# A change to a kernel

A Trainium2 kernel in raw Bass. Each change is traced through the code before it is run; then its result is given, and at the end why.

## The inputs

From the reference program:

~~~python
kernel_name = 'mk_adaln_attn_ffn_d1_seqx_r8_6647e6'
~~~

The reference program's inputs, by name, type and shape:

~~~text
x: float32 [4, 256, 128]
fside_Bx1x1024x16_0: float32 [4, 1, 128, 16]
cond_1024: float32 [4, 128]
L0_cond_W: float32 [128, 128]
L0_cond_fc_bias: float32 [128]
L0_attn_Wq: float32 [128, 1024]
L0_attn_Wkv: float32 [128, 2048]
L0_attn_Wo: float32 [1024, 128]
L0_attn_bo: float32 [128]
L0_attn_rel_emb: float32 [129, 64]
L0_cond2_W_z: float32 [128, 128]
L0_cond2_U_z: float32 [128, 128]
L0_cond2_C_z: float32 [128, 128]
L0_cond2_b_z: float32 [128]
L0_cond2_W_r: float32 [128, 128]
L0_cond2_U_r: float32 [128, 128]
L0_cond2_C_r: float32 [128, 128]
L0_cond2_b_r: float32 [128]
L0_cond2_W: float32 [128, 128]
L0_cond2_U: float32 [128, 128]
L0_cond2_C: float32 [128, 128]
L0_cond2_b: float32 [128]
L0_ffn_gate_w: float32 [8, 128]
L0_ffn_w_gate: float32 [8, 64, 128]
L0_ffn_w_up: float32 [8, 64, 128]
L0_ffn_w_down: float32 [8, 128, 64]
~~~

## The kernel

This version passes the check below. Parts that the changes do not touch are left out, as marked.

~~~python
from contextlib import ExitStack
import concourse.bass as bass
from concourse import mybir
F32 = mybir.dt.float32
F16 = mybir.dt.float16
BF16 = mybir.dt.bfloat16
U32 = mybir.dt.uint32
ALU = mybir.AluOpType
ACT = mybir.ActivationFunctionType
AX_X = mybir.AxisListType.X
B, T, D = 4, 256, 128
RANK = 16
HEADS, DH = 16, 64
PAIRS = HEADS // 2
INNER = HEADS * DH
POS = 64
CH = 64
NCH = T // CH
GROUPS = NCH * B
RW = 2 * T - 1
EW = T + CH - 1
SCALE = DH ** -0.5
# ... lines 23 to 29 stand in the diff
          w_z, u_z, c_z, b_z, w_r, u_r, c_r, b_r, w_c, u_c, c_c, b_c,
          gate_w, w_gate, w_up, w_down, out):
    with ExitStack() as ctx:
        def sb(name, shape, dt=F32):
            return ctx.enter_context(nc.sbuf_tensor(name, shape, dt))
        def sem(name):
            return ctx.enter_context(nc.semaphore(name))
        bank = [ctx.enter_context(nc.psum_tensor(f"bank{i}", [128, 512], F32)) for i in range(8)]
        skew = nc.dram_tensor("skew", (PAIRS, 128, EW), F32, kind="Internal").ap()
        ident = sb("ident", [128, 128])
        flip = sb("flip", [128, 128])
        ones4 = sb("ones4", [128, 4])
        x_nat = sb("x_nat", [128, B * T // 128, D])
        f_nat = sb("f_nat", [128, B, RANK])
        cond_nat = sb("cond_nat", [B, D])
        w_nat = sb("w_nat", [128, D])
        rel_nat = sb("rel_nat", [128, 2, DH])
        rel_end = sb("rel_end", [128, 2])
        cols = sb("cols", [128, 5])
        wq_sb = sb("wq_sb", [128, INNER])
        wkv_sb = sb("wkv_sb", [128, 2 * INNER])
        wo_sb = sb("wo_sb", [128, PAIRS, D])
        wx = sb("wx", [128, 3, D])
        wu = sb("wu", [128, 3, D])
        wc = sb("wc", [128, 3, D])
        gate_nat = sb("gate_nat", [EXPERTS, D])
        ffn_nat = sb("ffn_nat", [128, 3, 512])
        xT = sb("xT", [128, B * T])
        wT = sb("wT", [128, D])
# ... lines 59 to 61 left out
        mix = sb("mix", [128, B, D])
        yT = sb("yT", [128, B * T])
        kT = sb("kT", [128, B, PAIRS, T])
        qT = sb("qT", [128, NCH, B, PAIRS, CH])
        v_sb = sb("v_sb", [128, B, PAIRS, 2, 128])
        rext = sb("rext", [128, RW + 1])
        vbias = sb("vbias", [128, 3, B])
        ffnT = sb("ffnT", [128, 3, 512])
        gateT = sb("gateT", [128, EXPERTS])
        qa = sb("qa", [128, 2, 128])
        qb = sb("qb", [128, 2, 128])
        e_sb = sb("e_sb", [128, 4, EW])
        pos = sb("pos", [128, PAIRS, T])
        s_sb = sb("s_sb", [128, 2, T])
        p_sb = sb("p_sb", [128, 2, T])
        pt_sb = sb("pt_sb", [128, 2, T])
        nmax = sb("nmax", [128, PAIRS])
        rsum = sb("rsum", [128, PAIRS])
        rinv = sb("rinv", [128, PAIRS])
        o_sb = sb("o_sb", [128, PAIRS, DH])
        oT = sb("oT", [128, PAIRS, CH])
# ... lines 83 to 91 stand in the diff
        xs = sb("xs", [128, B, STEPS_TILE])
        lg = sb("lg", [128, EXPERTS])
        top = sb("top", [128, 8])
        idx = sb("idx", [128, 8], U32)
        idxf = sb("idxf", [128, 1])
        rw = sb("rw", [128, 1])
        rw2 = sb("rw2", [128, 1])
        pad = sb("pad", [128, 4])
        hist_pad = sb("hist_pad", [128, 1])
# ... lines 101 to 107 left out
        y_out = sb("y_out", [128, D])
        ld = {n: sem(f"ld_{n}") for n in ("x", "cond", "rel", "w", "att", "gru", "ffn")}
        consts = sem("consts")
        setup_pe = sem("setup_pe")
        setup_act = sem("setup_act")
        setup_dve = sem("setup_dve")
        dve_self = sem("dve_self")
        kqv_pe, kqv_act, kqv_dve = sem("kqv_pe"), sem("kqv_act"), sem("kqv_dve")
        qa_ready, qb_ready = sem("qa_ready"), sem("qb_ready")
        qr_done, e_ready = sem("qr_done"), sem("e_ready")
        e_stored = [sem(f"e_stored{u}") for u in range(PAIRS)]
        pos_in = [sem(f"pos_in{u}") for u in range(PAIRS)]
        qk_done, s_ready, p_ready = sem("qk_done"), sem("s_ready"), sem("p_ready")
        t_done, pt_ready, pv_done, o_ready = sem("t_done"), sem("pt_ready"), sem("pv_done"), sem("o_ready")
        rinv_ready = sem("rinv_ready")
# ... lines 123 to 134 stand in the diff
                                                      sem("y_done"), sem("y_ok"))
        act_free = sem("act_free")
# ... lines 137 to 142 stand in the diff
                return copy(kT[:, 2 * s:2 * s + 2, a, :], src[:, :].rearrange("p (b n) -> p b n", b=2))
            if kind == "q":
                return copy(qT[:, :, 2 * s:2 * s + 2, a, :], src[:, :].rearrange("p (b c n) -> p c b n", b=2, c=NCH))
            return copy(v_sb[:, a // 2, 4 * s:4 * s + 4, a % 2, :], src[:, :].rearrange("p (h d) -> p h d", h=4))
        @block.sync
        def _(sp):
            sp.dma_start(x_nat[:, :, :], x.rearrange("b (a p) d -> p (b a) d", p=128)).then_inc(ld["x"], 16)
            sp.dma_start(f_nat[:, :, :], side.rearrange("b a p r -> p (b a) r")).then_inc(ld["cond"], 16)
            sp.dma_start(cond_nat[:, :], cond).then_inc(ld["cond"], 16)
            sp.dma_start(w_nat[:, :], w_cond).then_inc(ld["cond"], 16)
            for k, vec in enumerate((fc_bias, bo, b_r, b_z, b_c)):
                sp.dma_start(cols[:, k:k + 1], col(vec)).then_inc(ld["cond"], 16)
            for e in range(2):
                sp.dma_start(rel_nat[:, e, :], rel[0:128, :]).then_inc(ld["rel"], 16)
                sp.dma_start(rel_end[e * DH:(e + 1) * DH, 0:1], rel[2 * POS:2 * POS + 1, :].rearrange("a d -> d a")).then_inc(ld["rel"], 16)
                sp.dma_start(rel_end[e * DH:(e + 1) * DH, 1:2], rel[0:1, :].rearrange("a d -> d a")).then_inc(ld["rel"], 16)
            def skew_unit(g, u):
                sp.wait_ge(e_ready, g * PAIRS + u + 1)
                sp.dma_start(skew[u], e_sb[:, u % 4, :]).then_inc(e_stored[u], 16)
            def unskew_unit(g, u):
                sp.wait_ge(e_stored[u], g * 16 + 16)
                for e in range(2):
                    src = skew[u, e * CH:(e + 1) * CH, :].copy()
                    src = bass.AP(tensor=src.tensor, offset=src.offset + CH - 1, ap=[[EW - 1, CH], [1, T]])
                    sp.dma_start(pos[e * CH:(e + 1) * CH, u, :], src).then_inc(pos_in[u], 16)
# ... lines 168 to 174 left out
            with sp.Fori(0, GROUPS - 1) as i:
                skew_group(i + 1)
            with sp.Fori(0, B * T // TOK) as i:
                row = sp.snap(i * STEPS_TILE)
                sp.wait_ge(y_ok, i + 1)
                for b in range(B):
                    sp.dma_start(out[b, bass.ds(row, STEPS_TILE), :],
                                 y_out[b * STEPS_TILE:(b + 1) * STEPS_TILE, :]).then_inc(stored, 16)
            sp.wait_ge(stored, 16 * B * B * T // TOK)
        @block.gpsimd
        def _(pool):
            pool.memset(ident[:, :], 0.0).then_inc(consts, 1)
            pool.memset(flip[:, :], 0.0).then_inc(consts, 1)
            pool.memset(qa[:, :, :], 0.0).then_inc(consts, 1)
            pool.memset(qb[:, :, :], 0.0).then_inc(consts, 1)
            for e in range(EXPERTS):
                pool.memset(iota[:, e:e + 1], float(e))
            pool.memset(rext[:, :], 0.0).then_inc(consts, 1)
            pool.memset(hist_pad[:, :], 0.0).then_inc(hist_ok, 2)
            pool.wait_ge(consts, 5)
            pool.affine_select(out=ident[:, :], in_=ident[:, :], compare_op=ALU.not_equal, fill=1.0,
# ... lines 196 to 198 left out
            def stage(dst, ready, used, g, u, first):
                n = g * PAIRS + u
                if not (first and u < 2):
                    pool.wait_ge(used, n - 1)
                for e in range(2):
                    h = slice(e * DH, (e + 1) * DH)
                    ins = pool.tensor_copy(dst[h, u % 2, e * CH:(e + 1) * CH], qT2[h, bass.ds(n * CH, CH)])
                ins.then_inc(ready, 1)
            qT2 = qT[:, :, :, :, :].rearrange("p c b h n -> p (c b h n)")
            pool.wait_ge(kqv_act, KQV_ACT)
            pool.wait_ge(kqv_dve, KQV_DVE)
            for u in range(PAIRS):
                stage(qa, qa_ready, qr_done, 0, u, True)
            def both(i, u):
                stage(qa, qa_ready, qr_done, i + 1, u, False)
# ... lines 214 to 229 stand in the diff
            pe.wait_ge(consts, 7)
            pe.wait_ge(ld["x"], 16)
            for s in range(2):
                for k in range(4):
                    ins = pe.transpose(bank[s][:, k * 128:(k + 1) * 128], x_nat[:, s * 4 + k, :], ident[:, :])
                ins.then_inc(setup_pe, 1)
            pe.wait_ge(ld["cond"], 128)
            pe.transpose(bank[2][:, 0:128], w_nat[:, :], ident[:, :])
            pe.transpose(bank[2][:, 128:128 + B], cond_nat[:, :], ident[0:B, 0:B]).then_inc(setup_pe, 1)
            for b in range(B):
                ins = pe.transpose(bank[3][0:RANK, b * 128:(b + 1) * 128], f_nat[:, b, :], ident[:, :])
            ins.then_inc(setup_pe, 1)
# ... lines 242 to 244 left out
            for b in range(B):
                ins = mm(bank[5][:, b * 128:(b + 1) * 128], fT[:, b, :], fT[:, b, :], start=True, stop=True)
            ins.then_inc(setup_pe, 1)
            pe.wait_ge(setup_dve, 5)
            pe.wait_ge(setup_act, 3)
            for b in range(B):
                mm(bank[7 - b][:, 0:T], mix[:, b, :], xT[:, b * T:(b + 1) * T],
                   start=True, stop=True).then_inc(setup_pe, 1)
            pe.wait_ge(ld["ffn"], 64)
            for j in range(3):
                for k in range(4):
                    ins = pe.transpose(bank[j][:, k * 128:(k + 1) * 128], ffn_nat[:, j, k * 128:(k + 1) * 128], ident[:, :])
                ins.then_inc(setup_pe, 1)
            pe.wait_ge(ld["gru"], 144)
            pe.transpose(bank[3][:, 0:EXPERTS], gate_nat[:, :], ident[0:EXPERTS, 0:EXPERTS])
            for k in range(3):
                ins = mm(bank[3][:, 16 + 4 * k:20 + 4 * k], wc[:, k, :], condT[:, :], start=True, stop=True)
            ins.then_inc(setup_pe, 1)
# ... lines 263 to 266 left out
            for n, (kind, a, s) in enumerate(KQV):
                if n >= 8:
                    pe.wait_ge(*((kqv_act, n // 2 - 3) if n % 2 == 0 else (kqv_dve, (n - 1) // 2 - 3)))
                half = slice(s * 512, (s + 1) * 512)
                if kind == "k":
                    ins = mm(bank[n % 8][:, :], wkv_sb[:, a * 128:(a + 1) * 128], yT[:, half], start=True, stop=True)
                elif kind == "q":
                    ins = mm(bank[n % 8][:, :], wq_sb[:, a * 128:(a + 1) * 128], yT[:, half], start=True, stop=True)
                else:
                    ins = mm(bank[n % 8][:, :], yT[:, a * 128:(a + 1) * 128], wkv_sb[:, INNER + s * 512:INNER + (s + 1) * 512],
                             start=True, stop=True)
# ... lines 278 to 321 stand in the diff
                        if ahead:
                            positions(g + 1, u, False)
                        scores(g, u, first)
                    if 1 <= u <= PAIRS:
                        transpose_p(g, u - 1, first)
                    if u >= 2:
# ... lines 328 to 377 stand in the diff
                pe.wait_ge(hs_ok, i + 1)
                if not first:
                    pe.wait_ge(fdve, i * FD)
                mm(bank[3][:, 0:EXPERTS], hflat, gateT[:, :], start=True, stop=True).then_inc(lg_done, 1)
                mm(bank[4][:, :], hflat, ffnT[:, 0, :], start=True, stop=True).then_inc(gu_done, 1)
                mm(bank[5][:, :], hflat, ffnT[:, 1, :], start=True, stop=True).then_inc(gu_done, 1)
                mm(bank[6][:, 0:D], xs[:, :, :].rearrange("p b t -> p (b t)"), ident[:, :], start=True, stop=False)
                pe.wait_ge(fdve, i * FD + FD - 1)
                for k in range(4):
                    ins = pe.transpose(bank[7][:, k * 128:(k + 1) * 128],
                                       act_h[:, 2 * k:2 * k + 2, :].rearrange("p e n -> p (e n)"), ident[:, :])
                ins.then_inc(at_done, 1)
                pe.wait_ge(aT_ok, i + 1)
                for k in range(4):
                    ins = mm(bank[6][:, 0:D], aT[:, k, :], ffnT[:, 2, k * 128:(k + 1) * 128], start=False, stop=(k == 3))
                ins.then_inc(y_done, 1)
            tile(0, True)
            with pe.Fori(1, B * T // TOK) as i:
                tile(i, False)
        @block.scalar
        def _(act):
            act.dma_start(wkv_sb[:, :], wkv).then_inc(ld["att"], 16)
            act.dma_start(wq_sb[:, :], wq).then_inc(ld["att"], 16)
            act.dma_start(wo_sb[:, :, :], wo.rearrange("(u p) d -> p u d", p=128)).then_inc(ld["att"], 16)
            for k, (w_, u_, c_) in enumerate(((w_r, u_r, c_r), (w_z, u_z, c_z), (w_c, u_c, c_c))):
                act.dma_start(wx[:, k, :], w_).then_inc(ld["gru"], 16)
# ... lines 404 to 406 left out
            for j, w_ in enumerate((w_gate, w_up)):
# ... lines 408 to 411 left out
            cp = lambda o, i: act.activation(o, i, ACT.Copy)
            act.wait_ge(setup_pe, 3)
            cp(wT[:, :], bank[2][:, 0:128]).then_inc(setup_act, 1)
            act.wait_ge(setup_pe, 4)
            cp(fT[:, :, :].rearrange("p b n -> p (b n)"), bank[3][0:RANK, :]).then_inc(setup_act, 1)
            act.wait_ge(setup_pe, 5)
            cp(rext[:, T - POS:T + POS], bank[4][:, 0:128]).then_inc(setup_act, 1)
            act.wait_ge(setup_dve, 3)
            for b in range(B):
                act.wait_ge(setup_pe, 7 + b)
                act.activation(yT[:, b * T:(b + 1) * T], bank[7 - b][:, 0:T], ACT.Gelu,
                               bias=ybias[:, b:b + 1]).then_inc(setup_act, 1)
            for j in range(3):
                act.wait_ge(setup_pe, 11 + j)
                cp(ffnT[:, j, :], bank[j][:, :]).then_inc(setup_act, 1)
            for n, item in enumerate(KQV):
# ... lines 428 to 439 stand in the diff
                if not (first and u < 2):
# ... lines 441 to 452 stand in the diff
                    if ahead:
                        move_e(g + 1, u, False)
                project(g)
# ... lines 456 to 482 stand in the diff
                act.wait_ge(fdve, i * FD + 7)
                act.activation(th[:, :, :], gm[:, :, :], ACT.Tanh, scale=0.5).then_inc(th_ok, 1)
                act.wait_ge(at_done, i + 1)
                cp(aT[:, :, :].rearrange("p a n -> p (a n)"), bank[7][:, :]).then_inc(aT_ok, 1)
            tile(0, True)
            with act.Fori(1, B * T // TOK) as i:
                tile(i, False)
        @block.vector
        def _(dve):
            cp = dve.tensor_copy
            count = [0]
            def link(ins):
                count[0] += 1
                ins.then_inc(dve_self, 1)
                dve.wait_ge(dve_self, count[0])
            dve.wait_ge(setup_pe, 1)
            cp(xT[:, 0:512], bank[0][:, :]).then_inc(setup_dve, 1)
            dve.wait_ge(setup_pe, 3)
            cp(xT[:, 512:1024], bank[1][:, :])
            dve.wait_ge(setup_act, 1)
            cp(condT[:, :], bank[2][:, 128:128 + B]).then_inc(setup_dve, 1)
            dve.wait_ge(setup_dve, 2)
            dve.tensor_scalar(ybias[:, :], condT[:, :], cols[:, 0:1], None, ALU.add).then_inc(setup_dve, 1)
            dve.wait_ge(setup_pe, 6)
            dve.wait_ge(setup_act, 1)
            for b in range(B):
                ins = dve.scalar_tensor_tensor(mix[:, b, :], bank[5][:, b * 128:(b + 1) * 128], 1.0 / (D * RANK), wT[:, :],
                                               ALU.mult, ALU.add)
            ins.then_inc(setup_dve, 2)
            dve.wait_ge(consts, 5)
            dve.tensor_scalar(rext[:, 0:T - POS], rext[:, 0:T - POS], rel_end[:, 0:1], None, ALU.add).then_inc(setup_dve, 1)
            dve.tensor_scalar(rext[:, T + POS:RW], rext[:, T + POS:RW], rel_end[:, 1:2], None, ALU.add).then_inc(setup_dve, 1)
            dve.wait_ge(setup_pe, 14)
            cp(gateT[:, :], bank[3][:, 0:EXPERTS]).then_inc(setup_dve, 1)
            for k in range(3):
                dve.tensor_scalar(vbias[:, k, :], bank[3][:, 16 + 4 * k:20 + 4 * k], cols[:, 2 + k:3 + k], None,
                                  ALU.add).then_inc(setup_dve, 1)
            for n, item in enumerate(KQV):
                if n % 2 == 1:
                    dve.wait_ge(kqv_pe, n + 1)
                    kqv_out(item, bank[n % 8], cp).then_inc(kqv_dve, 1)
            for k in range(3):
                link(cp(parts[:, k, 0, :], wu[:, k, :]))
                link(dve.tensor_tensor(up32[:, :], wu[:, k, :], parts[:, k, 0, :], ALU.subtract))
# ... lines 527 to 552 stand in the diff
                if u == 0 and not first:
# ... lines 554 to 562 stand in the diff
                        scores(g, u, first)
                    if 1 <= u <= PAIRS:
# ... lines 565 to 613 stand in the diff
                    n[0] += 1
                    ins.then_inc(fdve, 1)
                    if wait:
                        dve.wait_ge(fdve, i * FD + n[0])
                dve.wait_ge(lg_done, i + 1)
                step(cp(lg[:, :], bank[3][:, 0:EXPERTS]))
                dve.memset(pad[:, 2:3], 0.0)
                step(dve.max(top[:, :], lg[:, :]))
                dve.memset(pad[:, 3:4], 0.0)
                step(dve.max_index(idx[:, :], top[:, :], lg[:, :]))
                step(cp(idxf[:, :], idx[:, 0:1]))
                dve.wait_ge(rwt_ok, i + 1)
                step(dve.tensor_scalar(rw2[:, :], rw[:, :], 0.5, 0.5, ALU.mult, ALU.add))
                step(dve.tensor_scalar(mask[:, :], iota[:, :], idxf[:, :], rw2[:, :], ALU.is_equal, ALU.mult))
                dve.wait_ge(gu_done, 2 * i + 2)
                m3 = mask[:, :].unsqueeze(2).broadcast_to([128, EXPERTS, HID])
                pre = lambda k: bank[k][:, :].rearrange("p (e n) -> p e n", e=EXPERTS)
                step(dve.tensor_tensor(gm[:, :, :], pre(4), m3, ALU.mult))
                step(dve.tensor_tensor(um[:, :, :], pre(5), m3, ALU.mult))
                dve.wait_ge(th_ok, i + 1)
                step(dve.scalar_tensor_tensor(sg[:, :, :], th[:, :, :], 1.0, gm[:, :, :], ALU.add, ALU.mult))
                step(dve.scalar_tensor_tensor(act_h[:, :, :], sg[:, :, :], 0.5, um[:, :, :], ALU.mult, ALU.mult))
                assert n[0] == FD - 1
                dve.wait_ge(y_done, i + 1)
                if not first:
                    dve.wait_ge(stored, i * 16 * B)
                ins = cp(y_out[:, :], bank[6][:, 0:D])
                step(ins)
# ... lines 642 to 644 left out
            with dve.Fori(1, B * T // TOK) as i:
                tile(i, False)
KQV = [("q", a, s) for a in range(PAIRS) for s in range(2)] + [("k", a, s) for a in range(PAIRS) for s in range(2)] \
    + [("v", a, s) for a in range(B * T // 128) for s in range(2)]
# ... lines 649 to 657 left out
def kernel(**inputs):
# ... lines 659 to 664 left out
    for name in _INS:
        a = _np.ascontiguousarray(inputs[name])
        arrays[f"in_{name}"] = a
        args.append(nc.dram_tensor(f"in_{name}", a.shape, _mybir.dt.from_np(a.dtype), kind="ExternalInput").ap())
    out = nc.dram_tensor("out", (B, T, D), _mybir.dt.float32, kind="ExternalOutput").ap()
# ... lines 670 to 672 left out
~~~

## The check

Each version is built for the chip and then run in the instruction-level simulator with its race detector on. The run must end, and the outputs must be finite and agree with the reference within bounds. A version can fail by a data race, a semaphore race, a deadlock, NaN or inf, wrong values, a read of memory that it has not written, or a refusal by the build. The simulator fills memory that was never written with NaN and refuses most reads of bytes that still belong to an earlier tile.

## Change 1, to the kernel above

~~~diff
--- before.py
+++ after.py
@@ -23,7 +23,10 @@
 EXPERTS, HID = 8, 64
 LOWEST = 3.0e38
 SPLIT = 4096.0
-UNROLL = 8
+PERIOD = 16
+BLOCK = PERIOD // 2
+EARLY = 5
+OVERLAP = GROUPS - EARLY
 TOK = 128
 STEPS_TILE = TOK // B
 def build(nc, x, side, cond, w_cond, fc_bias, wq, wkv, wo, bo, rel,
@@ -83,9 +86,10 @@
         x1T = sb("x1T", [128, T, B])
         up32 = sb("up32", [128, D])
         parts = sb("parts", [128, 3, 3, D], BF16)
-        uw = sb("uw", [128, 3, 2, 2, 3, D], BF16)
+        uw = sb("uw", [128, 3, 2, 3, D], BF16)
+        trz = sb("trz", [128, 2, 2, B])
         st = {n: sb(n, [128, 2, B], dt) for n, dt in (
-            ("tr", F32), ("tz", F32), ("hh", F32), ("d", F32), ("d8", F32), ("q1", F16), ("q8", F32), ("q2", F16),
+            ("hh", F32), ("d8", F32), ("q1", F16), ("q8", F32), ("q2", F16),
             ("b1", F16), ("b8", F32), ("b2", F16), ("z8", F32), ("g1", F16), ("g8", F32), ("g2", F16))}
         hist = x_nat[:, :, :].rearrange("p a d -> p (a d)").rearrange("p (t b) -> p t b", b=B)
         hs = sb("hs", [128, B, STEPS_TILE])
@@ -123,12 +127,12 @@
         ot_done, oT_ready, wo_done, x1_ready = sem("ot_done"), sem("oT_ready"), sem("wo_done"), sem("x1_ready")
         u_self = sem("u_self")
         gru_init = sem("gru_init")
-        xp_done = sem("xp_done")
-        r_pre, z_pre, c_pre = sem("r_pre"), sem("z_pre"), sem("c_pre")
-        tr_ok, tz_ok, hh_ok = sem("tr_ok"), sem("tz_ok"), sem("hh_ok")
+        bits_set, seed_ok = sem("bits_set"), sem("seed_ok")
+        rz_pre, c_pre = sem("rz_pre"), sem("c_pre")
+        trz_ok, hh_ok = sem("trz_ok"), sem("hh_ok")
         q1_ok, q8_ok, q2_ok = sem("q1_ok"), sem("q8_ok"), sem("q2_ok")
         b1_ok, b8_ok, b2_ok, z8_ok = sem("b1_ok"), sem("b8_ok"), sem("b2_ok"), sem("z8_ok")
-        g1_ok, g8_ok, g2_ok, d8_ok, d_ok = sem("g1_ok"), sem("g8_ok"), sem("g2_ok"), sem("d8_ok"), sem("d_ok")
+        g1_ok, g8_ok, g2_ok, d8_ok = sem("g1_ok"), sem("g8_ok"), sem("g2_ok"), sem("d8_ok")
         hist_ok = sem("hist_ok")
         hs_ok, lg_done, gu_done, th_ok = sem("hs_ok"), sem("lg_done"), sem("gu_done"), sem("th_ok")
         rwt_ok, fdve, at_done, aT_ok, y_done, y_ok = (sem("rwt_ok"), sem("fdve"), sem("at_done"), sem("aT_ok"),
@@ -137,6 +141,30 @@
         stored = sem("stored")
         block = ctx.enter_context(nc.Block())
         col = lambda v: v.rearrange("(p a) -> p a", a=1)
+        def due(k, lag):
+            for back in range(2):
+                if (k + PERIOD * back - lag) % 2 == 0 and 0 <= k + PERIOD * back - lag < PERIOD:
+                    return (k + PERIOD * back - lag) // 2, back
+            return None
+        def periods(engine, body):
+            body(0, ((True, True), (False, False)), False)
+            with engine.Fori(1, OVERLAP - 1) as i:
+                body(i, ((True, True), (True, True)), False)
+            body(OVERLAP - 1, ((True, False), (True, True)), False)
+            body(OVERLAP, ((False, False), (True, False)), False)
+            with engine.Fori(OVERLAP + 1, T // PERIOD - 1) as i:
+                body(i, ((False, False), (False, False)), False)
+            body(T // PERIOD - 1, ((False, False), (False, False)), True)
+        def e_bank(u, beside):
+            return bank[3] if beside else bank[u % 2]
+        def s_bank(u, beside):
+            return bank[4] if beside else bank[2 + u % 2]
+        def o_bank(u, beside):
+            return bank[6 + u % 2] if beside else bank[4 + u % 2]
+        def rz_cols(k):
+            return bank[k // BLOCK][:, (k % BLOCK) * 2 * B:(k % BLOCK + 1) * 2 * B]
+        def c_cols(k):
+            return bank[2][:, k * B:(k + 1) * B]
         def kqv_out(item, src, copy):
             kind, a, s = item
             if kind == "k":
@@ -214,16 +242,28 @@
             for u in range(PAIRS):
                 both(0, u)
                 stage(qb, qb_ready, qk_done, 0, u, True)
-            with pool.Fori(1, GROUPS - 1) as i:
+            with pool.Fori(1, EARLY) as i:
                 for u in range(PAIRS):
                     both(i, u)
                     stage(qb, qb_ready, qk_done, i, u, False)
-            for u in range(PAIRS):
-                stage(qb, qb_ready, qk_done, GROUPS - 1, u, False)
-            with pool.Fori(0, T // UNROLL) as i:
-                for k in range(UNROLL):
-                    pool.wait_ge(d_ok, i * UNROLL + k + 2)
-                    pool.tensor_copy(hist[:, bass.ds(i * UNROLL + k, 1), :], st["d"][:, k % 2:k % 2 + 1, :]).then_inc(hist_ok, 1)
+            stage(qb, qb_ready, qk_done, EARLY, 0, False)
+            stage(qa, qa_ready, qr_done, EARLY + 1, 0, False)
+            def period(i, qa_units, qb_units):
+                for k in range(PERIOD):
+                    if k % 2:
+                        u, g = k // 2 + 1, i + EARLY
+                        if u < qb_units:
+                            stage(qb, qb_ready, qk_done, g, u, False)
+                        if u < qa_units:
+                            stage(qa, qa_ready, qr_done, g + 1, u, False)
+                    pool.wait_ge(d8_ok, i * PERIOD + k + 2)
+                    pool.tensor_copy(hist[:, bass.ds(i * PERIOD + k, 1), :], st["d8"][:, k % 2:k % 2 + 1, :]).then_inc(hist_ok, 1)
+            with pool.Fori(0, OVERLAP - 2) as i:
+                period(i, PAIRS + 1, PAIRS + 1)
+            period(OVERLAP - 2, PAIRS, PAIRS + 1)
+            period(OVERLAP - 1, 0, PAIRS)
+            with pool.Fori(OVERLAP, T // PERIOD) as i:
+                period(i, 0, 0)
         @block.tensor
         def _(pe):
             mm = pe.matmul
@@ -278,44 +318,56 @@
                 ins.then_inc(kqv_pe, 1)
             kT2 = kT[:, :, :, :].rearrange("p b h n -> p (b h n)")
             v2 = v_sb[:, :, :, :, :].rearrange("p b h r d -> p (b h r d)")
-            def positions(g, u, first):
-                n = g * PAIRS + u
-                pe.wait_ge(qa_ready, n + 1)
-                if not (first and u < 2):
-                    pe.wait_ge(e_ready, n - 1)
-                mm(bank[u % 2][:, 0:EW], qa[:, u % 2, :], rext[:, bass.ds(T - CH - (g // B) * CH, EW)],
-                   start=True, stop=True).then_inc(qr_done, 1)
-            def scores(g, u, first):
+            def positions(g, u, first, beside=False, half=None):
+                n = g * PAIRS + u
+                w, at = (EW, 0) if half is None else (EW - EW // 2, 0) if half == 0 else (EW // 2, EW - EW // 2)
+                if half != 1:
+                    pe.wait_ge(qa_ready, n + 1)
+                    if beside:
+                        pe.wait_ge(e_ready, n)
+                    elif not (first and u < 2):
+                        pe.wait_ge(e_ready, n - 1)
+                ins = mm(e_bank(u, beside)[:, at:at + w], qa[:, u % 2, :], rext[:, bass.ds(T - CH - (g // B) * CH + at, w)],
+                         start=True, stop=True)
+                if half != 0:
+                    ins.then_inc(qr_done, 1)
+            def scores(g, u, first, beside=False):
                 n = g * PAIRS + u
                 pe.wait_ge(qb_ready, n + 1)
-                if not (first and u < 2):
+                if beside:
+                    pe.wait_ge(s_ready, n)
+                elif not (first and u < 2):
                     pe.wait_ge(s_ready, n - 1)
-                mm(bank[2 + u % 2][:, 0:T], qb[:, u % 2, :], kT2[:, bass.ds(((g % B) * PAIRS + u) * T, T)],
+                mm(s_bank(u, beside)[:, 0:T], qb[:, u % 2, :], kT2[:, bass.ds(((g % B) * PAIRS + u) * T, T)],
                    start=True, stop=True).then_inc(qk_done, 1)
-            def transpose_p(g, u, first):
+            def transpose_p(g, u, first, beside=False):
                 n = g * PAIRS + u
                 pe.wait_ge(p_ready, n + 1)
                 if not (first and u < 2):
                     pe.wait_ge(o_ready, n - 1)
                 for r in range(2):
-                    ins = pe.transpose(bank[4 + u % 2][:, r * 128:(r + 1) * 128], p_sb[:, u % 2, r * 128:(r + 1) * 128], ident[:, :])
+                    ins = pe.transpose(o_bank(u, beside)[:, r * 128:(r + 1) * 128], p_sb[:, u % 2, r * 128:(r + 1) * 128], ident[:, :])
                 ins.then_inc(t_done, 1)
-            def values(g, u):
+            def values(g, u, beside=False):
                 n = g * PAIRS + u
                 pe.wait_ge(pt_ready, n + 1)
                 for r in range(2):
-                    ins = mm(bank[4 + u % 2][:, T:T + 128], pt_sb[:, u % 2, r * 128:(r + 1) * 128],
+                    ins = mm(o_bank(u, beside)[:, T:T + 128], pt_sb[:, u % 2, r * 128:(r + 1) * 128],
                              v2[:, bass.ds((((g % B) * PAIRS + u) * 2 + r) * 128, 128)], start=(r == 0), stop=(r == 1))
                 ins.then_inc(pv_done, 1)
-            def project(g):
+            def heads_apart(g, beside=False):
                 pe.wait_ge(o_ready, g * PAIRS + PAIRS)
                 for u in range(0, PAIRS, 2):
-                    ins = pe.transpose(bank[6][:, u * 64:u * 64 + 128], o_sb[:, u:u + 2, :].rearrange("p u d -> p (u d)"), ident[:, :])
+                    ins = pe.transpose(bank[5 if beside else 6][:, u * 64:u * 64 + 128],
+                                       o_sb[:, u:u + 2, :].rearrange("p u d -> p (u d)"), ident[:, :])
                 ins.then_inc(ot_done, 1)
-                pe.wait_ge(oT_ready, g * 4 + 4)
-                for u in range(PAIRS):
-                    ins = mm(bank[7][:, 0:CH], wo_sb[:, u, :], oT[:, u, :], start=(u == 0), stop=(u == PAIRS - 1))
-                ins.then_inc(wo_done, 1)
+            def project(g, units, beside=False):
+                if units[0] == 0:
+                    pe.wait_ge(oT_ready, g * 4 + 4)
+                for u in units:
+                    ins = mm(bank[5 if beside else 7][:, 0:CH], wo_sb[:, u, :], oT[:, u, :], start=(u == 0), stop=(u == PAIRS - 1))
+                if units[-1] == PAIRS - 1:
+                    ins.then_inc(wo_done, 1)
             def group(g, ahead, first):
                 for u in range(PAIRS + 2):
                     if u < PAIRS:
@@ -328,50 +380,82 @@
                         values(g, u - 2)
                 if not first:
                     pe.wait_ge(x1_ready, g)
-                project(g)
+                heads_apart(g)
+                project(g, range(PAIRS))
             pe.wait_ge(kqv_act, KQV_ACT)
             pe.wait_ge(kqv_dve, KQV_DVE)
             for u in range(PAIRS):
                 positions(0, u, True)
             group(0, True, True)
-            with pe.Fori(1, GROUPS - 1) as i:
+            with pe.Fori(1, EARLY) as i:
                 group(i, True, False)
-            group(GROUPS - 1, False, False)
             x1f = x1T[:, :, :].rearrange("p t b -> p (t b)")
-            pe.wait_ge(x1_ready, GROUPS)
-            pe.wait_ge(gru_init, 6)
-            with pe.Fori(0, 2) as c:
-                pe.wait_ge(g1_ok, c * 128 + 1)
-                for k in range(3):
-                    mm(bank[k][:, :], wx[:, k, :], x1f[:, bass.ds(c * 512, 512)], start=True, stop=True)
-                    mm(bank[k][:, :], ident[:, :], vbias[:, k:k + 1, :].broadcast_to([128, 128, B]), start=False, stop=True,
-                       skip_group_check=True)
-                with pe.Fori(0, 128 // UNROLL) as i:
-                    for k in range(UNROLL):
-                        t = c * 128 + i * UNROLL + k
-                        w = bass.ds((i * UNROLL + k) * B, B)
-                        now, before = k % 2, 1 - k % 2
-                        def product(gate, use, low, operand):
-                            for j in range(3):
-                                last = mm(bank[gate][:, w], uw[:, gate, use, low, j, :], operand, start=False, stop=True,
-                                          skip_group_check=True)
-                            return last
-                        pe.wait_ge(b1_ok, t + 1)
-                        product(0, 1, 0, st["b1"][:, before, :])
-                        product(1, 1, 0, st["b1"][:, before, :])
-                        pe.wait_ge(b2_ok, t + 1)
-                        product(0, 1, 1, st["b2"][:, before, :])
-                        product(1, 1, 1, st["b2"][:, before, :])
-                        pe.wait_ge(g1_ok, t + 1)
-                        product(0, 0, 0, st["g1"][:, before, :])
-                        product(1, 0, 0, st["g1"][:, before, :])
-                        pe.wait_ge(g2_ok, t + 1)
-                        product(0, 0, 1, st["g2"][:, before, :]).then_inc(r_pre, 1)
-                        product(1, 0, 1, st["g2"][:, before, :]).then_inc(z_pre, 1)
-                        pe.wait_ge(q1_ok, t + 1)
-                        product(2, 0, 0, st["q1"][:, now, :])
-                        pe.wait_ge(q2_ok, t + 1)
-                        product(2, 0, 1, st["q2"][:, now, :]).then_inc(c_pre, 1)
+            pe.wait_ge(x1_ready, EARLY)
+            pe.wait_ge(e_ready, (EARLY + 1) * PAIRS)
+            for k in range(3):
+                ins = mm(bank[k][:, 0:BLOCK * 2 * B], ident[:, :], x1f[:, 0:BLOCK * 2 * B], start=True, stop=True)
+            ins.then_inc(bits_set, 1)
+            def inputs(i, block, gate):
+                x_ = x1T[:, bass.ds(i * PERIOD + block * BLOCK, BLOCK), :]
+                if gate < 2:
+                    o_ = bank[block][:, 0:BLOCK * 2 * B].rearrange("p (t g b) -> p t g b", g=2, b=B)[:, :, gate, :]
+                else:
+                    o_ = bank[2][:, block * BLOCK * B:(block + 1) * BLOCK * B].rearrange("p (t b) -> p t b", b=B)
+                mm(o_, wx[:, gate, :], x_, start=False, stop=True, skip_group_check=True)
+            pe.wait_ge(seed_ok, 1)
+            for gate in range(3):
+                inputs(0, 0, gate)
+            pe.wait_ge(gru_init, 5)
+            def window(i, k, groups, last):
+                g = i + EARLY
+                for back, (there, ahead) in enumerate(groups):
+                    if not there:
+                        continue
+                    if due(k, 2) and due(k, 2)[1] == back:
+                        transpose_p(g - back, due(k, 2)[0], False, True)
+                    if due(k, 3) and due(k, 3)[1] == back:
+                        values(g - back, due(k, 3)[0], True)
+                    if back == 0 and k % 2 == 0:
+                        scores(g, k // 2, False, True)
+                    if back == 0 and ahead:
+                        positions(g + 1, k // 2, False, True, k % 2)
+                    if back == 1 and k == 3:
+                        pe.wait_ge(x1_ready, g - 1)
+                        heads_apart(g - 1, True)
+                    if back == 1 and 5 <= k < 9:
+                        project(g - 1, (2 * k - 10, 2 * k - 9), True)
+                if k in (1, 3, 5):
+                    if k == 1:
+                        pe.wait_ge(seed_ok, 2 * i + 2)
+                    inputs(i, 1, k // 2)
+                if k in (11, 13, 15) and not last:
+                    if k == 11:
+                        pe.wait_ge(seed_ok, 2 * i + 3)
+                        pe.wait_ge(x1_ready, READY(i))
+                    inputs(i + 1, 0, k // 2 - 5)
+            def READY(i):
+                return ((i + 1) // 4 + 1) * 4
+            def period(i, groups, last):
+                for k in range(PERIOD):
+                    t = i * PERIOD + k
+                    now, before = k % 2, 1 - k % 2
+                    def product(out_, gate, use, operand, low):
+                        for j in range(3 - low):
+                            ins = mm(out_, uw[:, gate, use, j, :], operand, start=False, stop=True, skip_group_check=True)
+                        return ins
+                    for use, name, ok in ((1, "b", (b1_ok, b2_ok)), (0, "g", (g1_ok, g2_ok))):
+                        for low in range(2):
+                            pe.wait_ge(ok[low], t + 1)
+                            for gate in range(2):
+                                ins = product(rz_cols(k)[:, gate * B:(gate + 1) * B], gate, use,
+                                              st[f"{name}{low + 1}"][:, before, :], low)
+                    ins.then_inc(rz_pre, 1)
+                    window(i, k, groups, last)
+                    pe.wait_ge(q1_ok, t + 1)
+                    product(c_cols(k), 2, 0, st["q1"][:, now, :], 0)
+                    pe.wait_ge(q2_ok, t + 1)
+                    product(c_cols(k), 2, 0, st["q2"][:, now, :], 1).then_inc(c_pre, 1)
+            periods(pe, period)
             pe.wait_ge(hh_ok, T)
             def tile(i, first):
                 hflat = hs[:, :, :].rearrange("p b t -> p (b t)")
@@ -428,12 +512,12 @@
                 if n % 2 == 0:
                     act.wait_ge(kqv_pe, n + 1)
                     kqv_out(item, bank[n % 8], cp).then_inc(kqv_act, 1)
-            def move_e(g, u, first):
+            def move_e(g, u, first, beside=False):
                 n = g * PAIRS + u
                 act.wait_ge(qr_done, n + 1)
                 if not (first and u < 4):
                     act.wait_ge(e_stored[(u - 4) % PAIRS], 16 * g + (16 if u >= 4 else 0))
-                cp(e_sb[:, u % 4, :], bank[u % 2][:, 0:EW]).then_inc(e_ready, 1)
+                cp(e_sb[:, u % 4, :], e_bank(u, beside)[:, 0:EW]).then_inc(e_ready, 1)
             def exps(g, u, first):
                 n = g * PAIRS + u
                 act.wait_ge(s_ready, n + 1)
@@ -441,12 +525,12 @@
                     act.wait_ge(t_done, n - 1)
                 act.activation(p_sb[:, u % 2, :], s_sb[:, u % 2, :], ACT.Exp, bias=nmax[:, u:u + 1], scale=-1.0,
                                accum_out=rsum[:, u:u + 1]).then_inc(p_ready, 1)
-            def project(g):
+            def project(g, beside=False):
                 act.wait_ge(ot_done, g + 1)
                 for odd in range(2):
                     for e in range(2):
                         cp(oT[e * DH:(e + 1) * DH, odd::2, :],
-                           bank[6][odd * DH:(odd + 1) * DH, :].rearrange("p (u n) -> p u n", u=4)[:, :, e * CH:(e + 1) * CH]).then_inc(oT_ready, 1)
+                           bank[5 if beside else 6][odd * DH:(odd + 1) * DH, :].rearrange("p (u n) -> p u n", u=4)[:, :, e * CH:(e + 1) * CH]).then_inc(oT_ready, 1)
             def group(g, ahead, first):
                 for u in range(PAIRS):
                     exps(g, u, first)
@@ -456,27 +540,31 @@
             for u in range(PAIRS):
                 move_e(0, u, True)
             group(0, True, True)
-            with act.Fori(1, GROUPS - 1) as i:
+            with act.Fori(1, EARLY) as i:
                 group(i, True, False)
-            group(GROUPS - 1, False, False)
-            with act.Fori(0, 2) as c:
-                with act.Fori(0, 128 // UNROLL) as i:
-                    for k in range(UNROLL):
-                        t = c * 128 + i * UNROLL + k
-                        w = bass.ds((i * UNROLL + k) * B, B)
-                        now = k % 2
-                        act.wait_ge(r_pre, t + 1)
-                        act.activation(st["tr"][:, now, :], bank[0][:, w], ACT.Tanh, scale=0.5).then_inc(tr_ok, 1)
-                        act.wait_ge(z_pre, t + 1)
-                        act.activation(st["tz"][:, now, :], bank[1][:, w], ACT.Tanh, scale=0.5).then_inc(tz_ok, 1)
-                        act.wait_ge(c_pre, t + 1)
-                        act.activation(st["hh"][:, now, :], bank[2][:, w], ACT.Tanh).then_inc(hh_ok, 1)
+            def period(i, groups, last):
+                g = i + EARLY
+                for k in range(PERIOD):
+                    for back, (there, ahead) in enumerate(groups):
+                        if there and due(k, 2) and due(k, 2)[1] == back:
+                            exps(g - back, due(k, 2)[0], False)
+                            if ahead:
+                                move_e(g - back + 1, due(k, 2)[0], False, True)
+                        if there and back == 1 and k == 5:
+                            project(g - 1, True)
+                    t = i * PERIOD + k
+                    now = k % 2
+                    act.wait_ge(rz_pre, t + 1)
+                    act.activation(trz[:, now, :, :].rearrange("p g b -> p (g b)"), rz_cols(k), ACT.Tanh, scale=0.5).then_inc(trz_ok, 1)
+                    act.wait_ge(c_pre, t + 1)
+                    act.activation(st["hh"][:, now, :], c_cols(k), ACT.Tanh).then_inc(hh_ok, 1)
+            periods(act, period)
             def tile(i, first):
                 act.wait_ge(hist_ok, i * STEPS_TILE + STEPS_TILE + 2)
                 if not first:
                     act.wait_ge(y_done, i)
                 act.activation(hs[:, :, :], hist[:, bass.ds(i * STEPS_TILE, STEPS_TILE), :].rearrange("p t b -> p b t"),
-                               ACT.Copy, scale=0.5)
+                               ACT.Copy, scale=0.5 / SPLIT)
                 cp(xs[:, :, :], x1T[:, bass.ds(i * STEPS_TILE, STEPS_TILE), :].rearrange("p t b -> p b t")).then_inc(hs_ok, 1)
                 act.wait_ge(fdve, i * FD + 2)
                 act.activation(rw[:, :], top[:, 0:1], ACT.Tanh, scale=0.5).then_inc(rwt_ok, 1)
@@ -527,26 +615,25 @@
                 link(cp(parts[:, k, 1, :], up32[:, :]))
                 link(dve.tensor_tensor(parts[:, k, 2, :], up32[:, :], parts[:, k, 1, :], ALU.subtract))
                 for use, s in enumerate((0.5, -0.25) if k < 2 else (0.25,)):
-                    for low in range(2):
-                        ins = dve.tensor_scalar(uw[:, k, use, low, :, :], parts[:, k, :, :], s / SPLIT ** low, None, ALU.mult)
+                    ins = dve.tensor_scalar(uw[:, k, use, :, :], parts[:, k, :, :], s / SPLIT, None, ALU.mult)
             ins.then_inc(gru_init, 1)
-            def scores(g, u, first):
+            def scores(g, u, first, beside=False):
                 n = g * PAIRS + u
                 dve.wait_ge(qk_done, n + 1)
                 dve.wait_ge(pos_in[u], 32 * g + 32)
                 if not (first and u < 2):
                     dve.wait_ge(p_ready, n - 1)
                 dve.memset(pad[:, u % 2:u % 2 + 1], 0.0)
-                dve.tensor_tensor_reduce(out=s_sb[:, u % 2, :], in0=bank[2 + u % 2][:, 0:T], in1=pos[:, u, :], scale=-SCALE,
+                dve.tensor_tensor_reduce(out=s_sb[:, u % 2, :], in0=s_bank(u, beside)[:, 0:T], in1=pos[:, u, :], scale=-SCALE,
                                          scalar=LOWEST, op0=ALU.add, op1=ALU.min, accum_out=nmax[:, u:u + 1]).then_inc(s_ready, 1)
-            def move_pt(g, u, first):
+            def move_pt(g, u, first, beside=False):
                 n = g * PAIRS + u
                 dve.wait_ge(t_done, n + 1)
                 if not (first and u < 2):
                     dve.wait_ge(pv_done, n - 1)
-                cp(pt_sb[:, u % 2, :], bank[4 + u % 2][:, 0:T]).then_inc(pt_ready, 1)
+                cp(pt_sb[:, u % 2, :], o_bank(u, beside)[:, 0:T]).then_inc(pt_ready, 1)
                 dve.reciprocal(rinv[:, u:u + 1], rsum[:, u:u + 1]).then_inc(rinv_ready, 1)
-            def normalize(g, u, first):
+            def normalize(g, u, first, beside=False):
                 n = g * PAIRS + u
                 dve.wait_ge(pv_done, n + 1)
                 dve.wait_ge(rinv_ready, n + 1)
@@ -554,9 +641,13 @@
                     dve.wait_ge(ot_done, g)
                 for e in range(2):
                     h = slice(e * CH, (e + 1) * CH)
-                    ins = dve.tensor_scalar(o_sb[h, u, :], bank[4 + u % 2][h, T + e * DH:T + (e + 1) * DH], rinv[h, u:u + 1],
+                    ins = dve.tensor_scalar(o_sb[h, u, :], o_bank(u, beside)[h, T + e * DH:T + (e + 1) * DH], rinv[h, u:u + 1],
                                             None, ALU.mult)
                 ins.then_inc(o_ready, 1)
+            def residual(g, beside=False):
+                dve.wait_ge(wo_done, g + 1)
+                dve.scalar_tensor_tensor(x1f[:, bass.DynSlice((g // B) * CH * B + g % B, CH, B)], bank[5 if beside else 7][:, 0:CH],
+                                         cols[:, 1:2], xT[:, bass.ds((g % B) * T + (g // B) * CH, CH)], ALU.add, ALU.add).then_inc(x1_ready, 1)
             def group(g, first):
                 for u in range(PAIRS + 2):
                     if u < PAIRS:
@@ -565,49 +656,65 @@
                         move_pt(g, u - 1, first)
                     if u >= 2:
                         normalize(g, u - 2, first)
-                dve.wait_ge(wo_done, g + 1)
-                dve.scalar_tensor_tensor(x1f[:, bass.DynSlice((g // B) * CH * B + g % B, CH, B)], bank[7][:, 0:CH], cols[:, 1:2],
-                                         xT[:, bass.ds((g % B) * T + (g // B) * CH, CH)], ALU.add, ALU.add).then_inc(x1_ready, 1)
+                residual(g)
             x1f = x1T[:, :, :].rearrange("p t b -> p (t b)")
             group(0, True)
-            with dve.Fori(1, GROUPS) as i:
+            with dve.Fori(1, EARLY) as i:
                 group(i, False)
-            for n in ("d", "d8"):
-                dve.memset(st[n][:, 1, :], 0.0).then_inc(gru_init, 1)
-            for n, s in (("b1", b1_ok), ("b2", b2_ok), ("g1", g1_ok), ("g2", g2_ok)):
-                dve.memset(st[n][:, 1, :], 0.0).then_inc(s, 1)
-            dve.memset(st["b8"][:, 1, :], 0.0).then_inc(gru_init, 3)
-            dve.wait_ge(gru_init, 6)
-            dve.memset(st["z8"][:, 1, :], 0.0).then_inc(d_ok, 1)
-            with dve.Fori(0, T // UNROLL) as i:
-                for k in range(UNROLL):
-                    t = i * UNROLL + k
+            for n, ok in (("b1", b1_ok), ("b2", b2_ok), ("g1", g1_ok), ("g2", g2_ok), ("d8", d8_ok)):
+                dve.memset(st[n][:, 1, :], 0.0).then_inc(ok, 1)
+            dve.memset(st["b8"][:, 1, :], 0.0).then_inc(gru_init, 4)
+            def seed(block):
+                cp(bank[block][:, 0:BLOCK * 2 * B].rearrange("p (t c) -> p t c", t=BLOCK),
+                   vbias[:, 0:2, :].rearrange("p g b -> p (g b)").unsqueeze(1).broadcast_to([128, BLOCK, 2 * B]))
+                cp(bank[2][:, block * BLOCK * B:(block + 1) * BLOCK * B].rearrange("p (t b) -> p t b", b=B),
+                   vbias[:, 2:3, :].broadcast_to([128, BLOCK, B])).then_inc(seed_ok, 1)
+            dve.wait_ge(bits_set, 1)
+            seed(0)
+            def window(i, k, groups, last):
+                g = i + EARLY
+                for back, (there, ahead) in enumerate(groups):
+                    if not there:
+                        continue
+                    if due(k, 4) and due(k, 4)[1] == back:
+                        normalize(g - back, due(k, 4)[0], False, True)
+                    if due(k, 2) and due(k, 2)[1] == back:
+                        move_pt(g - back, due(k, 2)[0], False, True)
+                    if back == 0 and k % 2:
+                        scores(g, k // 2, False, True)
+                    if back == 1 and k == 9:
+                        residual(g - 1, True)
+                if k == 0 or (k == 9 and not last):
+                    seed(0 if k else 1)
+            def period(i, groups, last):
+                for k in range(PERIOD):
+                    window(i, k, groups, last)
+                    t = i * PERIOD + k
                     now, before = k % 2, 1 - k % 2
                     s = {n: a[:, now, :] for n, a in st.items()}
-                    prev = {n: a[:, before, :] for n, a in st.items()}
+                    tr, tz = trz[:, now, 0, :], trz[:, now, 1, :]
+                    d8 = st["d8"][:, before, :]
                     stt = dve.scalar_tensor_tensor
-                    dve.wait_ge(d_ok, t + 1)
-                    dve.wait_ge(tr_ok, t + 1)
-                    stt(s["q1"], s["tr"], 1.0, prev["d"], ALU.add, ALU.mult).then_inc(q1_ok, 1)
-                    stt(s["q8"], s["tr"], 1.0, prev["d8"], ALU.add, ALU.mult).then_inc(q8_ok, 1)
+                    dve.wait_ge(d8_ok, t + 1)
+                    dve.wait_ge(trz_ok, t + 1)
+                    stt(s["q1"], tr, 1.0, d8, ALU.add, ALU.mult).then_inc(q1_ok, 1)
+                    stt(s["q8"], tr, 1.0, d8, ALU.add, ALU.mult).then_inc(q8_ok, 1)
+                    stt(s["b1"], tz, -1.0, d8, ALU.add, ALU.mult).then_inc(b1_ok, 1)
                     dve.wait_ge(q8_ok, t + 1)
-                    stt(s["q2"], s["q1"], -SPLIT, s["q8"], ALU.mult, ALU.add).then_inc(q2_ok, 1)
-                    dve.wait_ge(tz_ok, t + 1)
-                    stt(s["b1"], s["tz"], -1.0, prev["d"], ALU.add, ALU.mult).then_inc(b1_ok, 1)
-                    stt(s["b8"], s["tz"], -1.0, prev["d8"], ALU.add, ALU.mult).then_inc(b8_ok, 1)
-                    dve.tensor_scalar(s["z8"], s["tz"], 1.0, SPLIT, ALU.add, ALU.mult).then_inc(z8_ok, 1)
+                    dve.tensor_tensor(s["q2"], s["q8"], s["q1"], ALU.subtract).then_inc(q2_ok, 1)
+                    stt(s["b8"], tz, -1.0, d8, ALU.add, ALU.mult).then_inc(b8_ok, 1)
+                    dve.tensor_scalar(s["z8"], tz, 1.0, SPLIT, ALU.add, ALU.mult).then_inc(z8_ok, 1)
                     dve.wait_ge(b8_ok, t + 1)
-                    stt(s["b2"], s["b1"], -SPLIT, s["b8"], ALU.mult, ALU.add).then_inc(b2_ok, 1)
+                    dve.tensor_tensor(s["b2"], s["b8"], s["b1"], ALU.subtract).then_inc(b2_ok, 1)
+                    dve.wait_ge(z8_ok, t + 1)
                     dve.wait_ge(hh_ok, t + 1)
-                    dve.wait_ge(z8_ok, t + 1)
-                    stt(s["g1"], s["tz"], 1.0, s["hh"], ALU.add, ALU.mult).then_inc(g1_ok, 1)
+                    dve.tensor_tensor(s["g1"], s["z8"], s["hh"], ALU.mult).then_inc(g1_ok, 1)
                     dve.tensor_tensor(s["g8"], s["z8"], s["hh"], ALU.mult).then_inc(g8_ok, 1)
                     dve.wait_ge(g8_ok, t + 1)
-                    stt(s["g2"], s["g1"], -SPLIT, s["g8"], ALU.mult, ALU.add).then_inc(g2_ok, 1)
+                    dve.tensor_tensor(s["g2"], s["g8"], s["g1"], ALU.subtract).then_inc(g2_ok, 1)
+                    dve.wait_ge(hist_ok, t + 1)
                     stt(s["d8"], s["b8"], -0.5, s["g8"], ALU.mult, ALU.add).then_inc(d8_ok, 1)
-                    dve.wait_ge(d8_ok, t + 1)
-                    dve.wait_ge(hist_ok, t + 1)
-                    dve.tensor_scalar(s["d"], s["d8"], 1.0 / SPLIT, None, ALU.mult).then_inc(d_ok, 1)
+            periods(dve, period)
             def tile(i, first):
                 n = [0]
                 def step(ins, wait=True):
~~~

### Trace

1. Hunks in order.
- Constants: UNROLL gone; PERIOD 16, BLOCK 8, EARLY 5, OVERLAP = 16 - 5 = 11.
- Buffers: `uw` loses its low axis; `trz` [128,2,2,B] replaces tr, tz; `d` goes.
- Semaphores: bits_set, seed_ok, rz_pre, trz_ok replace xp_done, r_pre, z_pre, tr_ok, tz_ok, d_ok.
- Helpers: due, periods, e_bank (3), s_bank (4), o_bank (6, 7), rz_cols (0, 1), c_cols (2).
- Pool: plain loop over 1..4, then `period`, with hist copied from d8.
- PE: half-width positions, split project, seeded input products, window, period.
- ACT: move_e, exps and project beside; one tanh over r and z; hs scale 0.5/SPLIT.
- DVE: residual, seed, window; recurrence on d8 only.

2. Loop bounds. If Fori's end is exclusive, `sp.Fori(0, GROUPS - 1)` with `skew_group(i + 1)` covers groups 1..15. Old PE: `Fori(1, GROUPS - 1)` covers 1..14 and then 15, which agrees. New PE: group 0, then 1..4, period i carries g = i + 5. T // PERIOD is 16. `periods`: body 0; 1..9; 10; 11; 12..14; 15. Group 15 lies in period 10, flags `((True, False), (True, True))`: no positions ahead. Period 11 drains group 15 at back 1 with ahead False. Covered.

3. `due`. due(k,2): even k>=2 gives ((k-2)/2, 0); k=0 gives (7, back 1). due(k,3): odd k>=3 gives ((k-3)/2, 0); k=1 gives (7,1). due(k,4): even k>=4 back 0; k=0 gives (6,1), k=2 gives (7,1). Units 0..7 each occur once.

4. Pool order. The early loop handles qa for groups 2..5 and qb for 1..4; `both(0,u)` gave qa group 1. Then qb (5,0) and qa (6,0). In period i, k odd gives u = 1..8: qb g=i+5 unit u, with u=8 being unit 0 of the next group since n = g*8+8. Buffer `u % 2` = 0 for both. Waits: `pool.wait_ge(used, n - 1)`; qb n needs qk_done n-1.
PE issues scores u at k=2u. qb for unit 1 is staged at Pool k=1, before its hist wait for step 1; PE needs it at k=2. Pool at k=1 has already waited d8_ok i*16+2 (step 0), which PE reaches first. qk_done n-1 for n = g*8+1 is unit 7 of the previous group: done.
Then qa (g+1, u=1): needs qr_done >= (g+1)*8, group g all done by the previous period. Unit 2 at k=3: needs qr_done (g+1)*8+1, inc'd by PE after half 1 at k=1. PE at step 1: its rz products, then window. Pool needs step 2's d8_ok only after its stage; fine. qa (g+1,2) overwrites slot 0, whose reader unit 0 finished both halves at k=1: matches.
Last trips: Fori(0, 9) is i=0..8, PAIRS+1 both. i=9: qa_units 8 gives (15, 1..7), qb_units 9 gives (15,0). qa (15,0) came at i=8, u=8 (g+1=14, unit 8). i=10: qb 1..7. Good.

5. ACT against PE in the period. At step k ACT runs exps (needs s_ready for u=(k-2)/2, from DVE window at k-1), then move_e (needs qr_done of unit (k-2)/2, halves at k-2 and k-1). All earlier. e_stored wait: `e_stored[(u-4)%8]` from SP. For move_e(g+1,u<4), it waits 16*(g+1): unit u+4 of group g stored, done earlier. Fine provided SP keeps up; SP's lines 168-174 are left out, and their order was the old one.
Unskew of group g+1 writes pos[u], which must come after scores of (g,u); with some SP lines omitted, what orders it is presumably s_ready. If unit u of g+1 unskewing waits s_ready g*8+u+1, DVE score u of g is at k=2u+1, and move_e (g+1,u) at 2u+2: no inversion.
DVE scores(g,u) needs pos_in for g, from the previous period's move_e. Unit 7 of group g+1 is moved at k=0 of the next period (back 1, `g - back + 1` = g), and scored at k=15. Good; but flag ahead at back 1 in period 0 is `(False, False)`, while group 5 unit 7 was moved by `group(4, True)`. In period 10, back 1 ahead True moves group 15 unit 7. Good. Period 11 back 1 False. Good.

6. PE waits beside. positions half 0 waits e_ready >= n: bank 3's previous unit moved; move of unit u-1 by ACT is at step 2(u-1)+2 = 2u. PE at k=2u window waits e_ready n, i.e. ACT step 2u's move_e, which precedes ACT's trz wait of step 2u. Before that ACT finished step 2u-1 (c_pre of 2u-1, already issued by PE). And exps at 2u for u-1 waits s_ready n' with DVE score at k=2u-1; and t_done n-1. exps(g,u-1) waits `t_done, n-1` for its own n: unit u-3 transposed, earlier. No cycle.
transpose_p at k=2u'+2 waits p_ready from ACT's same step before trz: fine. DVE move_pt at k (due 2) waits t_done for the same step: PE window at k occurs after rz products of k, which need b, g of step k-1 only, emitted by DVE in its preceding period step. Good. PE window order at even k from 2 on: transpose_p, scores, positions half 0. Scores waits s_ready n: unit u-1 scored at DVE k-1. Values at odd k waits pt_ready from DVE k-1. normalize at k even due 4 waits pv_done from PE k-1 and ot_done g. o_ready n-1 for transpose_p unit u-2: normalized DVE at k = 2(u-2)+4 = 2u, while transpose_p for u is at k=2u+2. Fine. But the DVE order within k: normalize before move_pt, except at k=2, where move_pt comes first; fine.

7. Projection. k=3 PE back 1: `x1_ready, g-1`, heads_apart waits o_ready all, last normalize at k=2. ACT project at k=5 waits ot_done, and is placed before trz 5. PE project at k=5 waits `oT_ready, g*4+4` in its window after rz_pre 5. ACT's copies precede its trz; no cycle. wo accumulates in bank 5 columns 0..63 while ACT reads bank 5 oT: PE waits oT_ready all 4 first. `start=(u==0)` clears bank 5's bits only. The transposes wrote bank 5 all 512; overwritten. Units at k=5..8: (0,1),(2,3),(4,5),(6,7). Residual DVE at k=9 waits wo_done from k=8. normalize of the next group at k=4 back 0 waits `ot_done, g` from k=3. Good. heads_apart for g waits x1_ready g: previous residual done before bank 5 is rewritten.

8. Entry to period 0. EARLY groups 0..4 in plain banks. PE waits x1_ready 5 and e_ready 48: bank 0, 1 positions of group 5 moved; banks 2..7 read by DVE/ACT done before x1_ready 5 (bank 6 by ACT oT, followed by wo). Then identity products over `x1f[:, 0:64]` set the bits: start clears each bank, sets columns 0..63 of banks 0,1,2. Are x1T positions t 0..15 written? Group g covers chunk g//B, batch g%B; after 4 groups, times 0..63 complete. Rz banks use 8*2*4 = 64 columns; bank 2 uses 16*4 = 64. Right.
Seeds: DVE writes PSUM in fp32, bits stay set, so products accumulate onto vbias, as the Trainium skill's PSUM page states (bit set means add). No later start in banks 0..2 during the recurrence: beside banks are 3..7. Good.

9. Seed timing and bank conflicts. `seed(0)` waits bits_set. The Trainium skill's PSUM page makes simultaneous use of one bank by two engines a collision. In period i, DVE window k=0: seed(1) writes bank 1 and bank 2 columns 32..63. Who uses bank 2 then? DVE's window 0 comes after step t-1's hh_ok (which ACT gave after reading bank 2); PE's c products of step t-1 precede. PE's next bank-2 write: inputs(i,1,2) at k=5 after seed_ok, or c products at k=0 after q1_ok, which DVE emits after its seed. Inputs(0,0,2) for period 0 comes after seed_ok 1, and unordered with seed(1) in period 0? DVE at k=0: body runs seed(1) right after `seed(0)` with normalize/move_pt absent, back 1 False; back 0 due(0,2) is None for back 0. So DVE goes on to seed(1) immediately, writing bank 1 then bank 2 columns 32..63, while PE runs `inputs(0,0,gate)` after seed_ok 1: gate 2 writes bank 2 columns 0..31. Is anything between? DVE between seed_ok 1 and seed(1)'s bank 2 copy has no wait on PE. So PE matmul into bank 2 and DVE copy into bank 2 are unordered: different columns, same bank and all quadrants.

10. That is a PSUM bank conflict by the page: TensorE write against a VectorE write at disjoint columns raises it. Timing: PE needs seed_ok latency plus two matmuls into bank 0 then bank 2; each input N = 32. DVE does seed_ok, then a 64-column copy of bank 1, then a 32-column copy of bank 2. Overlap is plausible. Whether the check flags only overlapping bytes or by bank is the question. Other such places follow.

11. DVE seed(0) at k=9: bank 0 and bank 2 columns 0..31. DVE reaches window 9 after step 8's end; that needed hh_ok for step 8, so PE's c products of step 8 are finished. PE at step 9 does rz products in bank 1 once g is ready: not bank 0 or 2. c products wait q1_ok of step 9, after seed. inputs at k=1,3,5 (block 1) are all before step 8's c products in PE order. ACT reads of bank 0 ended with step 7, bank 2 with hh 8. seed(1) at k=0 in period i>=1: bank 1, ACT read trz 15 done; PE inputs(i,0,2) issued at k=15 before c_pre of step 15. Clean. PE rz of step 0 writes bank 0. Clean.
inputs in bank 2 against ACT: k=5 inputs(i,1,2) in PE window after rz_pre 5, before c products of 5; ACT's hh read of step 4 finished, as g of step 4 needs hh_ok. Good. inputs to bank 1 at k=1 (block 1 gate 0), k=3 write bank 1 while ACT reads bank 0. inputs(i+1,0,·) at 11,13 write bank 0 while ACT reads bank 1. Good.

12. Period-0 order again: the only unpaced place is steps 9-10. PE waits `gru_init, 5` after the inputs; DVE's gru_init incs are 1+4, earlier, so they order nothing. PE rz products write bank 0 while DVE seed(1) writes bank 1: no clash. But inputs gate 2 in bank 2 against DVE bank 2 stays open. Nothing else closes it.

13. Numerics, briefly. d8 = SPLIT*d. q1 fp16 holds (tr+1)*d8: d up to about 2, times 2 times 4096 is 16384, under 65504. g1 = z8*hh <= 8192. Product low uses two parts: fine. Weights s/SPLIT in bf16: fine. hs scale 0.5/SPLIT matches. hist_ok: initial 2, `hist_ok, t+1` before writing d8[now], i.e. copies up to t-2 done: slot reader t-2. Good. d8 initial memset gives d8_ok 1.
Read of `d8` before by q1 after d8_ok t+1: fine. READY(i): i=2 gives 4, i=3 gives 8; group 7 is in period 2, its residual in period 3 at k=9, before k=11: PE waits x1_ready 8 there and DVE reaches 9 earlier. i=7 needs 12, group 11's residual in period 7 k=9. i=15 is last; i=11 needs 16, group 15 residual period 11 k=9. Good.
`seed_ok, 2*i+2` at k=1 and 2*i+3 at k=11: counts match. Initial b8 memset ordered against later writes by DVE's `d8_ok` waits.

14. Weighing. Every chain of waits closes, capacity shrinks, values agree. The one unclosed place is the start: PE `inputs(0, 0, 2)` and DVE's first `seed(1)` in bank 2, with no wait between. The columns are disjoint, so it fails only where the checker goes by bank or timing overlaps. PE matmuls on fp32 with 32 columns and their weight loads make an overlap with the DVE copies likely. A bank conflict is the leading failure forecast, with a pass if the checker looks only at shared bytes.

Verdict before the run: it fails with a data race (chance of passing: 57 in 100).

### Result

The version failed with a data race.

~~~text
PsumBankConflict: PSUM bank conflict (core 0): PE WRITE(bank2) and the earlier DVE WRITE(bank2) both use PSUM bank 2, partitions 0-31, and nothing orders them: the earlier instruction is DVE instruction #350 and engine PE is only synchronized with DVE instructions through #348.
Prior Instruction I-7178 : DVE TensorCopy out=[dt.float32@bank2_set+32:[[512, 128], [1, 32]]] in=[dt.float32@vbias_set+8:[[12, 128], [0, 8], [1, 4]]]  update:S[seed_ok]++1
Current Instruction I-2013 :  PE Matmult out=[dt.float32@bank2_set:[[512, 128], [1, 32]]] in=[dt.float32@x1T_set:[[1024, 128], [1, 32]], dt.float32@wx_set+256:[[384, 128], [1, 128]]] start_tensor_calc=False stop_tensor_calc=True tile_size=(128, 128) tile_position=(0, 0) 
~~~

## Trying a fix

Steps 9 and 10 found it: the PE write is `inputs(0, 0, 2)`, columns 0..31 of bank 2; DVE #350 is the copy of `seed(1)` at `bank2_set+32`. PE's `seed_ok` wait reaches only #348. A second `bits_set` increment must hold `seed(1)` back.

~~~diff
--- before.py
+++ after.py
@@ -402,8 +402,9 @@
                 else:
                     o_ = bank[2][:, block * BLOCK * B:(block + 1) * BLOCK * B].rearrange("p (t b) -> p t b", b=B)
-                mm(o_, wx[:, gate, :], x_, start=False, stop=True, skip_group_check=True)
+                return mm(o_, wx[:, gate, :], x_, start=False, stop=True, skip_group_check=True)
             pe.wait_ge(seed_ok, 1)
             for gate in range(3):
-                inputs(0, 0, gate)
+                ins = inputs(0, 0, gate)
+            ins.then_inc(bits_set, 1)
             pe.wait_ge(gru_init, 5)
             def window(i, k, groups, last):
@@ -672,4 +673,5 @@
             dve.wait_ge(bits_set, 1)
             seed(0)
+            dve.wait_ge(bits_set, 2)
             def window(i, k, groups, last):
                 g = i + EARLY
~~~

The last of the three input products raises `bits_set` to 2, and DVE writes the second seed only after that. PE needs just `seed_ok` 1 to get there, so no cycle forms, and the second increment follows the first wait through `seed(0)`. Later seeds follow `hh_ok`, which already covers PE's writes. The remaining risk is a fault that this one hid, in the overlapped attention, in the omitted sync lines or in the numerics. Chance of passing: 80 in 100.

The patched version failed with a data race.

~~~text
RaceCondition: Serialization hazard (Pool instruction with Q7 core 4 reading SBUF partitions 64-79 then Pool instruction with Q7 core 0 reading SBUF partitions 64-79): the earlier instruction is Pool instruction #202 and engine Pool is only synchronized with Pool instructions through #201 when the current instruction issues; two Q7 cores both reading, or both writing, the same 16 SBUF partitions at the same time can corrupt data and hang the Pool engine (seen on trn2 hardware). Make the Pool engine wait for the earlier instruction's completion before it issues the current one.
Earlier instruction:
I-605 :  PL TensorCopy out=[dt.float32@x_nat_set:R[Pool_tmp_610][[1024, 128], [1, 4]]] in=[dt.float32@d8_set:[[8, 128], [1, 4]]]  update:S[hist_ok]++1
Current instruction:
[cut]
~~~

### A second try, on top of the first

The bank 2 conflict is gone; the first try's cause held and a fault that it hid now shows. The earlier instruction, Pool #202, is the `hist` copy of `d8`: it starts at partition 0, so core 4 reads 64-79. The current one is cut; by its core 0 on 64-79 it can only be the `e == 1` copy of `stage`, whose operands start at 64. Pool knows Pool work only through #201. The change put `stage` between `hist` copies in Pool's `period`, and `used` waits say nothing of the last `hist` copy. The reverse is open too: the `hist` copy at odd k follows unit `k // 2 + 1`, which PE takes only in the next step, so `d8_ok` does not cover it. A repair needs Pool waits both ways: `hist_ok` at 2 + t before staging, and `ready` at n + 1 after each `stage`.

~~~diff
--- before.py
+++ after.py
@@ -233,4 +233,5 @@
                     ins = pool.tensor_copy(dst[h, u % 2, e * CH:(e + 1) * CH], qT2[h, bass.ds(n * CH, CH)])
                 ins.then_inc(ready, 1)
+                pool.wait_ge(ready, n + 1)
             qT2 = qT[:, :, :, :, :].rearrange("p c b h n -> p (c b h n)")
             pool.wait_ge(kqv_act, KQV_ACT)
@@ -253,4 +254,5 @@
                     if k % 2:
                         u, g = k // 2 + 1, i + EARLY
+                        pool.wait_ge(hist_ok, i * PERIOD + k + 2)
                         if u < qb_units:
                             stage(qb, qb_ready, qk_done, g, u, False)
~~~

Before step t = i * 16 + k, `hist_ok` stands at 2 from the memset plus t copies, so the first wait covers every earlier `hist` copy. `qa_ready` and `qb_ready` rise once per unit in order, so n + 1 covers the unit just staged. Both waits are for Pool's own issued work and cannot close a cycle. What remains is a further hidden fault in the overlapped periods, in the omitted sync lines or in the values. Chance of passing: 77 in 100.

The patched version passed the check.

The passing run confirms both causes on the check; nothing ran on a chip. The cure adds more order than needed: the wait in `stage` also binds the early groups and splits `qb` from `qa`, and the `hist_ok` wait stays in periods that stage nothing. Neither Pool hunk ran alone, and the message reports only a `hist` copy followed by a `stage` copy; the reverse direction is read from the code. The first try's "must hold `seed(1)` back" is too strong: only the bank 2 copy of `seed(1)` and the product `inputs(0, 0, 2)` need an order, and either order would do, such as a PE wait for `seed_ok` 2 before that product. The second try's "needs Pool waits both ways" is too strong as well: each direction needs an order after the earlier copy's completion, which a wait on another engine's later work can also give. The overlap of the change stays.

## Why change 1 failed

PSUM is shared by bank and 32-partition quadrant, so disjoint columns need order too. Before the change PE wrote the bias itself, by an identity product, and no other engine wrote these banks during the recurrence.

The second fault rests on another rule. A Pool instruction's Q7 cores are counted from the start partition of its operand, and one may run ahead of another. The `hist` copy covers 128 partitions from 0 and the `e == 1` copy covers 64 partitions from 64, so they put different cores on the same 16 partitions, and queue order does not separate them. The two copies of one `stage` share no partitions and do not clash. Before the change all staging came before the first `hist` copy, and that copy's `d_ok` wait was for a recurrence step that came after the whole attention, whose last score product waits for the last staging.

A chip could be harmed: the Trainium skill's PSUM page reports a collision for a TensorE write with a VectorE write at disjoint columns (one host), an error plus mostly dropped VectorE writes. It needs overlap in time. The Q7 hazard is real on trn2 as well.

The trace in hindsight. Step 9 decided the first fault by running period 0 by hand; step 12 correctly ruled out `gru_init`. Step 9's "due(0,2) is None for back 0" is loosely put: the call returns (7, 1), as step 3 says, and the branch is skipped because back is 0, so the finding stands. Step 4 says of unit 2 at k = 3 that Pool needs step 2's `d8_ok` only after its stage; Pool waits for it at k = 2, before that stage, and the wait after the stage is for step 3. No cycle results, since PE first needs that unit at k = 4.

Step 4 walked through the mixed Pool order only for deadlock and buffer reuse, and missed the second fault. Step 14's "The one unclosed place is the start" is therefore false, and so is its forecast of a pass if the checker looks only at shared bytes in PSUM, since the Pool fault would have failed that run.

The first result settles step 10's doubt: the checker goes by bank and quadrant and asks for order, so neither shared bytes nor likely timing is needed. Step 5's "presumably s_ready" rested on left-out SP lines; the patched version's pass shows no fault there.

To carry over. When an initial write to a PSUM bank is split into halves for pipelining, run the first period by hand and check that the second half's write is ordered with the other engine's use of the first half, even at disjoint columns, where both touch one 32-partition quadrant. When Pool compute instructions of different start partitions are interleaved and share partitions, check in both directions that the later one is ordered after the earlier one's completion, by a wait or an explicit drain, or through another engine.
